# A change to a kernel

A Trainium2 kernel in raw Bass. Each change is traced through the code before it is run; then its result is given, and at the end why.

## The inputs

From the reference program:

~~~python
kernel_name = 'mk_recurrent_d1_jaxref_r2_9564ea'
_drawn_inputs = setup_inputs
def setup_inputs(seed: int=0):
    np.random.seed(seed)
    _w = jnp.asarray
    def _L0_attn_setup():
        import jax, jax.numpy as jnp
        import numpy as np
        D_MODEL = 1024
        N_HEADS = 16
        HEAD_DIM = D_MODEL // N_HEADS
        SCALE = HEAD_DIM ** (-0.5)
        key = jax.random.key(seed)
        ks = jax.random.split(key, 9)
        B, L, D = (4, 2048, D_MODEL)
        s = 1.0 / np.sqrt(D)
        inp = {'x': jax.random.normal(ks[0], (B, L, D), dtype=jnp.float32)}
        inp['Wq'] = jax.random.normal(ks[1], (D, D), dtype=jnp.float32) * s
        inp['bq'] = jnp.zeros((D,), dtype=jnp.float32)
        inp['Wk'] = jax.random.normal(ks[2], (D, D), dtype=jnp.float32) * s
        inp['bk'] = jnp.zeros((D,), dtype=jnp.float32)
        inp['Wv'] = jax.random.normal(ks[3], (D, D), dtype=jnp.float32) * s
        inp['bv'] = jnp.zeros((D,), dtype=jnp.float32)
        inp['Wo'] = jax.random.normal(ks[4], (D, D), dtype=jnp.float32) * s
        inp['bo'] = jnp.zeros((D,), dtype=jnp.float32)
        return inp
    _L0_attn_in = _L0_attn_setup()
    def _L0_ffn_setup():
        import jax, jax.numpy as jnp
        import numpy as np
        E = 8
        K = 2
        CAP = 256
        H = 1024
        F = 4096
        key = jax.random.key(seed)
        ks = jax.random.split(key, 6)
        inp = {'hidden_states': jax.random.normal(ks[0], (2, 512, H), jnp.float32), 'router_w': jax.random.normal(ks[1], (E, H), jnp.float32) * (0.01 / np.sqrt(H)), 'w1': jax.random.normal(ks[2], (F, H), jnp.float32) * (1.0 / np.sqrt(H)), 'b1': jax.random.normal(ks[3], (F,), jnp.float32) * 0.01, 'w2': jax.random.normal(ks[4], (H, F), jnp.float32) * (1.0 / np.sqrt(F)), 'b2': jax.random.normal(ks[5], (H,), jnp.float32) * 0.01}
        return inp
    _L0_ffn_in = _L0_ffn_setup()
    _d = {'L0_attn_x': _L0_attn_in['x'], 'L0_attn_Wq': _L0_attn_in['Wq'], 'L0_attn_bq': _L0_attn_in['bq'], 'L0_attn_Wk': _L0_attn_in['Wk'], 'L0_attn_bk': _L0_attn_in['bk'], 'L0_attn_Wv': _L0_attn_in['Wv'], 'L0_attn_bv': _L0_attn_in['bv'], 'L0_attn_Wo': _L0_attn_in['Wo'], 'L0_attn_bo': _L0_attn_in['bo'], 'L0_ffn_router_w': _L0_ffn_in['router_w'], 'L0_ffn_w1': _L0_ffn_in['w1'], 'L0_ffn_b1': _L0_ffn_in['b1'], 'L0_ffn_w2': _L0_ffn_in['w2'], 'L0_ffn_b2': _L0_ffn_in['b2']}
    _x0 = _d['L0_attn_x']
    _d['L0_attn_x'] = jax.random.normal(jax.random.fold_in(jax.random.key(seed), 1), (4, 1024, 1024), dtype=_x0.dtype)
    del _x0
    return _d
def setup_inputs(seed=0):
    import zlib
    import numpy as np
    out = dict(_drawn_inputs(seed))
    spreads = {'L0_attn_bq': (0.0, 0.432),
     'L0_attn_bk': (0.0, 0.333),
     'L0_attn_bv': (0.0, 0.1),
     'L0_attn_bo': (0.0, 2.0)}
    factors = {'L0_ffn_b1': 8.0, 'L0_ffn_b2': 8.0}
    for name, (base, spread) in spreads.items():
        noise = np.random.default_rng([zlib.crc32(name.encode()), seed]).standard_normal(out[name].shape)
        drawn = base * np.exp(spread * noise) if base else spread * noise
        out[name] = jnp.asarray(drawn.astype(out[name].dtype))
    for name, factor in factors.items():
        out[name] = (out[name] * factor).astype(out[name].dtype)
    return out
~~~

## The kernel

This version passes the check below. Parts that the changes do not touch are left out, as marked.

~~~python
from contextlib import ExitStack
import numpy as np
import concourse.bass as bass
from concourse import mybir
F32 = mybir.dt.float32
F16 = mybir.dt.float16
I32 = mybir.dt.int32
U32 = mybir.dt.uint32
ALU = mybir.AluOpType
ACT = mybir.ActivationFunctionType
AX = mybir.AxisListType
ds = bass.ds
P = 128
TOKENS, D, F = 4096, 1024, 4096
# ... lines 15 to 23 left out
SLOTS = EXPERTS * CAPACITY
SLOT_TILES = SLOTS // P
BLOCK = 512
# ... lines 27 to 29 left out
GF = 512
ATT_GROUPS, FFN_GROUPS = D // GF, F // GF
GROUPS = ATT_GROUPS + FFN_GROUPS
# ... lines 33 to 43 left out
A_OF = {1: "11", 2: "12", 3: "S4", 4: "22", 5: "S1", 6: "S2", 7: "S3"}
B_OF = {1: "11", 2: "21", 3: "22", 4: "T4", 5: "T1", 6: "T2", 7: "T3"}
A_NAMES = ("11", "12", "S2", "S1", "S4", "S3", "22")
# ... lines 47 to 64 left out
def build(nc, x, x_t, w_kv, router, w_up, w_down, b_k, b_v, b_q, b_o, b_1, b_2, out):
# ... lines 66 to 76 left out
    with ExitStack() as ctx:
# ... lines 78 to 84 left out
        def part(at, n):
            at += 16
            return arena[:, at * 1024:at * 1024 + n * 1024]
# ... lines 88 to 127 left out
        UP_AT = {"11": 0, "12": 1, "22": 2, "S1": 0, "S4": 1, "S2": 2, "S3": 3}
# ... lines 129 to 133 left out
        def stored(eng, units):
            for u in range(3):
                last = [i for i in range(units) if i % 3 == u][-1:]
                for i in last:
                    eng.wait_ge(sum_stored[u], 16 * (i // 3 + 1))
        G_STAGE = {"11": 0, "12": 1, "S4": 1, "22": 2, "21": 3, "S3": 3, "S2": 4, "S1": 5}
# ... lines 140 to 150 left out
        def table(at, name_dims, **dims):
            n = int(np.prod(list(dims.values())))
            at += 1024 * CH
            return xnT_f[:, at:at + n].rearrange(name_dims, **dims)
# ... lines 155 to 177 left out
        before = xnT_f[:, 13568:13568 + P // 2].bitcast(F16)
# ... lines 179 to 242 left out
        x_filled = sem("x_filled")
        sums_done, sums_stored = sem("sums_done"), sem("sums_stored")
        xsum_done, xsum_hi, xsum_lo = sem("xsum_done"), sem("xsum_hi"), sem("xsum_lo")
        x11_saved, xraw_saved, xsum_saved = sem("x11_saved"), sem("xraw_saved"), sem("xsum_saved")
        x_loaded = [sem(f"x_loaded{j}") for j in range(7)]
        up_loaded, down_loaded = [sem(f"up_loaded{u}") for u in range(US)], [sem(f"down_loaded{u}") for u in range(DS)]
        up_hi, down_hi = sem("up_hi"), sem("down_hi")
        up_w, down_w = [sem(f"up_w{j}") for j in range(7)], [sem(f"down_w{j}") for j in range(7)]
        up_saved, down_saved = [sem(f"up_saved{j}") for j in range(7)], [sem(f"down_saved{j}") for j in range(7)]
        up_done, copy_ready, quad_sum, hidden = sem("up_done"), sem("copy_ready"), sem("quad_sum"), sem("hidden")
        kvq_loaded = [sem(f"kvq_loaded{f}") for f in range(KQ)]
        phi_ready, ctx_ready = sem("phi_ready"), sem("ctx_ready")
        g_sum, g_hi, g_lo = sem("g_sum"), sem("g_hi"), sem("g_lo")
        down_done, down_added = sem("down_done"), sem("down_added")
        row_loaded, s_stored = sem("row_loaded"), sem("s_stored")
        copied = sem("copied")
        gate_ready, fin_ready = sem("gate_ready"), sem("fin_ready")
        fs_loaded = [sem(f"fs_loaded{i}") for i in range(HALF_TILES)]
        fin_stored = [sem(f"fin_stored{i}") for i in range(PAIRS)]
        block = ctx.enter_context(nc.Block())
        INV_XW = 1.0 / (XS * WS)
        INV_XM = 1.0 / (XS * WM)
        def is_attention(n):
            return n % GROUPS >= FFN_GROUPS
        def attention_quad(k):
            return 4 * (k // (2 * GROUPS)) + k % (2 * GROUPS) - 2 * FFN_GROUPS
        def in_line(k):
            return k % 2 == 1 or k // 2 % GROUPS == 0
        def made(k):
            return ("11", "22", "12", "S2", "S1", "S4", "S3") if in_line(k) else DOWN_A_ORDER
        DOWN_A_ORDER = tuple(DOWN_A)
        def made_count(k, name):
            return 7 * k + made(k).index(name) + 1
        def ended_before(k):
            return k - 1 if k % (2 * GROUPS) and (k % 2 == 0 or k % (2 * GROUPS) == 1) else None
        def f_chunk(k, name):
            w = k // 2 % GROUPS
            w = w if w < FFN_GROUPS else w - FFN_GROUPS
            return 4 * w + 2 * (name[1] == "2") + k % 2
        def slots(k, name):
            at = (k // (2 * GROUPS)) * 2 * BLOCK + (name[0] == "2") * BLOCK
            return slice(at, at + BLOCK)
        def downs_under(n):
            if n % GROUPS == GROUPS - 2:
                return {3: (0,), 4: (1,), 5: (2,), 6: (3,)}
            return {3: (0,), 5: (1,)}
        def downs_in(k):
            if k == 0:
                return 0, (0, 1)
            if k % 2 and k < 2 * GROUPS:
                return (k - 1) // 2, {2 * GROUPS - 1: (4, 5, 6), 2 * GROUPS - 3: ()}.get(k, (2, 3))
            if k == 2 * GROUPS - 2:
# ... lines 295 to 301 stand in the diff
            return 14 * LAST + 14 * (t // 2) + 2 * j + t % 2
        LAST_TILES = (0, 1, 4, 5, 2, 3, 6, 7)
        def chain_bank(k):
            return out_bank(k % 2)
        def other_bank(k):
            return out_bank(1 - k % 2)
        P7_BANK, P4_BANK = out_bank(2), out_bank(3)
        def scores(u):
            return bank[2][0:EXPERTS + 1, u * BLOCK:(u + 1) * BLOCK]
        def by_token(u):
            n = (BLOCK // P) * (EXPERTS + 1)
            return bank[0][:, u * BLOCK:u * BLOCK + n].rearrange("p (t e) -> p t e", e=EXPERTS + 1)
        TRANSPOSED, KEPT = (bank[1], bank[3]), (bank[2], bank[3])
        def all_chunks(pair):
            return pair[:, :].rearrange("p (c t) -> p c t", c=CH)
        WKV_BEHIND = ((), (), (0,), (1, 2), (3, 4), (5, 6, 7, 8), (9, 10, 11), (12, 13, 14, 15))
        def read_selected(copy, u, s, pair, at, signal):
            c = slice(4 * (s % 2), 4 * (s % 2) + 4)
            both = bank[pair][:, :].rearrange("p (c w t) -> p c w t", c=4, w=2)
            copy(xT[u][:, s // 2, c, :], both[:, :, 0, :])
            copy(xnT[:, s // 2, c, at], both[:, :, 1, :]).then_inc(signal, 1)
        @block.sync
        def _(sp):
            sp.dma_start(rw_f[:, :, 0:EXPERTS], router).then_inc(router_loaded, 16)
            def load_xt(b, half):
                if b >= 2:
                    sp.wait_ge(scores_done if half else xt_half, b - 1)
                c = slice(CH // 2 * half, CH // 2 * (half + 1))
                sp.dma_start(xt_in[b % 2][:, c, :], x_t[b][:, c, :]).then_inc((xt_late if half else xt_loaded)[b % 2], 16)
            def load_wkv(q):
                if q >= WL:
                    sp.wait_ge(wkv_ready, q - WL + 1)
                sp.dma_start(kv_stage[q], w_kv[q]).then_inc(wkv_loaded[q % WL], 16)
            sp.dma_start(xt_in[0][:, 0:2, :], x_t[0][:, 0:2, :]).then_inc(xt_first, 16)
            sp.dma_start(xt_in[0][:, 2:4, :], x_t[0][:, 2:4, :]).then_inc(xt_loaded[0], 16)
            load_xt(0, 1)
            load_xt(1, 0)
            load_xt(1, 1)
            for u in range(2):
                sp.dma_start(x_in[u], x_tiles[u]).then_inc(kx_loaded[u], 16)
            load_wkv(0)
            for b, weights in ((2, (1, 2)), (3, (3, 4)), (4, (5, 6)), (5, (7, 8)), (6, (9, 10, 11)), (7, (12, 13, 14, 15))):
                for half in range(2):
                    load_xt(b, half)
                    for q in weights[half::2]:
                        load_wkv(q)
            sp.wait_ge(wkv_ready, SOON + 1)
            sp.dma_start(bk_row, b_k.to_broadcast((P, D))).then_inc(rows_loaded, 16)
            sp.wait_ge(wkv_ready, SOON + 2)
            sp.dma_start(bv_row, b_v.to_broadcast((P, D))).then_inc(v_row_loaded, 16)
            sp.dma_start(bq_c[:, :], b_q).then_inc(biases_loaded, 16)
            sp.dma_start(b1_c[:, :], b_1).then_inc(biases_loaded, 16)
# ... lines 354 to 357 left out
            def tile(t, u):
# ... lines 359 to 361 left out
                at = sp.value_load(start_i[0:1, ds(t, 1)], min_val=0, max_val=SLOTS)
# ... lines 363 to 366 left out
                sp.dma_start(win_dram[:, :, ds(at, P)], window[u]).then_inc(win_stored, 16)
# ... lines 368 to 396 left out
            def save_down(n, products):
                for j in products:
                    sp.wait_ge(down_w[j], 16 * (n + 1))
                    sp.dma_start(down_dram[n, j], down_ring[:, j]).then_inc(down_saved[j], 16)
                    if 7 * n + j + DS < 7 * GROUPS:
                        load_down_op(7 * n + j + DS)
# ... lines 403 to 418 left out
            sp.wait_ge(stage_act, 4 * pairs + 2)
            sp.wait_ge(stage_dve, 6 * pairs + 2)
            for c, at, n in ((0, 0, BLOCK), (4, 0, 2 * BLOCK)):
                for h in (HI, LO):
                    sp.dma_start(xraw_dram[c // 4][:, h, :, 0:n], xnT[:, h, c:c + 4, 2 * BLOCK + at:2 * BLOCK + at + n])\
                      .then_inc(xraw_saved if c else x11_saved, 16)
            sp.wait_ge(sums_done, 1)
            last = 2 * pairs
            at = sp.value_load(start_i[0:1, ds(last, 1)], min_val=0, max_val=SLOTS)
            sp.wait_ge(win_ready, last + 2)
            sp.wait_ge(win_stored, 16 * last + 32)
            apart(sp)
            sp.dma_start(win_dram[:, :, ds(at, P)], window[0]).then_inc(sums_stored, 16)
            load_up_op(US - 1)
            save_up(0, range(7))
            def save_x_sum(i, name):
                sp.wait_ge(xsum_lo, 16)
                sp.dma_start(xop_dram[X_NAMES.index(name)], t_stage[:, i]).then_inc(xsum_saved, 16)
            for d in range(DS):
                load_down_op(d)
            save_up(1, range(5))
            save_x_sum(0, "T1")
            save_down(0, (0,))
            save_up(1, (5,))
            save_down(0, (1,))
            save_up(1, (6,))
            save_x_sum(1, "T3")
            save_up(2, range(5))
            save_x_sum(2, "T4")
            save_down(0, (2,))
            save_up(2, (5,))
            save_down(0, (3,))
            save_up(2, (6,))
            save_x_sum(3, "T2")
            load_row(b_2)
            save_down(0, (4, 5, 6))
            for n in range(GROUPS - 1):
                for j in range(7):
                    save_up(2 * n + 3, (j,))
                    save_down(n + 1, downs_under(n).get(j, ()))
                if n == 0:
                    sp.wait_ge(down_added, 10)
                    load_row(b_o)
                if n == GROUPS - 3:
                    save_up(2 * n + 4, range(7))
                    save_down(n + 1, (2, 3, 4, 5, 6))
                elif n < GROUPS - 2:
                    save_up(2 * n + 4, (0, 1, 2))
                    save_down(n + 1, (2,))
                    save_up(2 * n + 4, (3, 4, 5))
                    save_down(n + 1, (3,))
# ... lines 470 to 476 stand in the diff
                    sp.wait_ge(xsum_saved, 64)
                    sp.wait_ge(x11_saved, 32)
                    sp.wait_ge(xraw_saved, 32)
                name = B_OF[UP[j]]
                c, s = X_AT[name]
                for h in (HI, LO):
                    src = (xop_dram[X_NAMES.index(name), :, h] if name[0] == "T"
                           else xraw_dram[c // 4][:, h, :, s:s + BLOCK])
# ... lines 485 to 490 stand in the diff
            load_row(b_2)
            for j in range(7):
                sp.wait_ge(down_saved[j], 16 * GROUPS)
            load_down(GROUPS)
            n0, k0 = GROUPS, 2 * GROUPS
            load_up(k0 + 1)
            load_up(k0 + 2)
            for n in range(n0, STEPS):
                if n < STEPS - 1:
                    load_up(2 * n + 3)
                    load_down(n + 1)
                    if n == n0:
                        load_row(b_o)
                    if n < STEPS - 2:
                        load_up(2 * n + 4)
                else:
                    sp.wait_ge(up_done, 7 * QUADS)
                    sp.wait_ge(s_stored, 128)
                    load_s(1, range(PAIRS))
            for i in range(HALF_TILES):
                sp.wait_ge(fs_loaded[i], 32)
        @block.gpsimd
        def _(pool):
            ch = Chain(pool, pool_consts)
            nc.gpsimd.memset(ones[:, :], 1.0)
            nc.gpsimd.memset(ones_f, 1.0)
            nc.gpsimd.memset(rw_f[:, :, EXPERTS:EXPERTS + 1], 1.0)
            nc.gpsimd.memset(zero_c[:, :], 0.0)
            nc.gpsimd.memset(nident[:, :], 0.0)
            nc.gpsimd.memset(rstd_t[:, :], 0.0)
            nc.gpsimd.memset(rank[:, TILES:TILES + 2], 0.0)
            nc.gpsimd.memset(rank_kept[:, TILES:TILES + 2], -1.0)
            nc.gpsimd.memset(run_mask[:, :, :], 1.0)
            nc.gpsimd.memset(go_on[:, :], 1.0)
            nc.gpsimd.iota(iota_i, [[1, P]], base=0, channel_multiplier=0)
            nc.gpsimd.iota(meta[:, :, 0], [[P, TILES]], base=0, channel_multiplier=1)
            nc.gpsimd.memset(meta_s[:, :, 0], NO_ROW)
            nc.gpsimd.memset(meta_s[:, :, 1], 0)
            ch.link(nc.gpsimd.memset(ident[:, :], 0.0))
            for t in range(0, TILES + 2, SEQ_TILES):
                nc.gpsimd.memset(go_on[:, t:t + 1], 0.0)
            nc.gpsimd.memset(run_mask[:, :, 0:1], 0.0)
            nc.gpsimd.affine_select(out=before[:, :], in_=ones[:, :], pattern=[[1, P]], compare_op=ALU.is_gt,
                                    fill=0.0, base=0, channel_multiplier=-1)
            ch.link(nc.gpsimd.affine_select(out=ident[:, :], in_=ident[:, :], pattern=[[-1, P]],
                                            compare_op=ALU.not_equal, fill=1.0, base=0,
                                            channel_multiplier=1))
            nc.gpsimd.affine_select(out=nident[:, :], in_=nident[:, :], pattern=[[-1, P]],
                                    compare_op=ALU.not_equal, fill=-1.0, base=0, channel_multiplier=1)
            for u in range(2):
                last = nc.gpsimd.tensor_copy(select[u][:, 0, :], ident[:, :])
            last.then_inc(const_ready, 1)
# ... lines 543 to 597 left out
            for i, n in enumerate((0, 1, 2, 3, 4, 5, 6, 8)):
                if n > FFN_GROUPS - 1:
                    save_s(FFN_GROUPS - 1, FIRST_SUMS + LAST_SUMS)
# ... lines 601 to 625 left out
            save_s(GROUPS + FFN_GROUPS - 1, FIRST_SUMS + LAST_SUMS)
# ... lines 627 to 635 left out
        def _(act):
# ... lines 637 to 669 left out
            with act.Fori(0, tails) as n:
                at = nc.s_assert_within(kept + n * P, 0, SLOTS)
                apart(act)
                act.dma_start(win_dram[:, :, ds(at, P)], zeros).then_inc(tail_stored, 16)
            def zero_columns():
                with act.Fori(0, tails) as n:
                    at = nc.s_assert_within(kept + n * P, 0, SLOTS)
                    for h in (HI, LO):
                        copy(xnT[:, h, 0:4, ds(at, P)], zero_c[:, :].unsqueeze(2).to_broadcast((P, 4, P)))
                copy(act_scratch[:, :], zero_c[:, :]).then_inc(x_filled, 1)
                act.wait_ge(x_filled, 1)
            def tile(t, u, first=False):
# ... lines 682 to 689 left out
                at = act.value_load(start_i[0:1, ds(t + 2, 1)], min_val=0, max_val=SLOTS)
                for s in (0, 2):
                    act.wait_ge(stage_done, 5 * t + 4 + 1 + s + 1)
                    apart(act)
                    read_selected(copy, 1 - u, s, 2 + (u + 1 + s) % 2, ds(at, P), stage_act)
# ... lines 695 to 729 left out
            def high_down(n, j):
                d = 7 * n + j
                act.wait_ge(down_loaded[d % DS], 16 * (d // DS + 1))
                if n:
                    act.wait_ge(down_done, 28 * (n - 1) + 4 * j + 4)
                    act.wait_ge(down_saved[j], 16 * n)
                elif j == 4:
                    stored(act, len(UNITS))
                nc.scalar.activation(down_ring[:, j, :, HI, :], down_stage[d % DS].rearrange("p (c n) -> p c n", c=2),
                                     ACT.Copy, scale=WM).then_inc(down_hi, 1)
# ... lines 740 to 754 left out
            KVQS = [(k, i) for k in range(QUADS) if is_attention(k // 2) for i in range(4)]
# ... lines 756 to 763 left out
            def value(k, i):
                name = VALUES[i]
                if name == "21":
                    act.wait_ge(up_done, 7 * k + UP.index(3) + 1)
                    if k:
                        act.wait_ge(g_lo, made_count(k - 1, "S3"))
# ... lines 770 to 774 left out
                if is_attention(k // 2):
                    a = 4 * attention_quad(k) + i
                    to = ("S2", "S1")[i % 2]
# ... lines 778 to 786 left out
                    if a % KVQ_HALF and ahead // KVQ_HALF == a // KVQ_HALF:
                        load_kvq(ahead)
                else:
                    nc.scalar.activation(g_block(name), src, ACT.Gelu, bias=b1_c[:, col:col + 1], scale=INV_XM)\
                      .then_inc(hidden, 1)
            def high_g(k, name):
                n = k // 2
                if name[0] == "S":
                    act.wait_ge(g_sum, 4 * k + ("S3", "S2", "S4", "S1").index(name) + 1)
                elif is_attention(n):
                    act.wait_ge(ctx_ready, 4 * attention_quad(k) + VALUES.index(name) + 1)
                else:
                    act.wait_ge(hidden, 4 * k + VALUES.index(name) + 1)
                if n:
                    act.wait_ge(down_done, 28 * n if in_line(k) else 28 * (n - 1) + 4 * DOWN_A.index(name) + 4)
                nc.scalar.activation(g_ops[:, A_NAMES.index(name), k % 2, HI, :], g_block(name), ACT.Copy,
                                     scale=CS if is_attention(n) else HS).then_inc(g_hi, 1)
            def gate(half, i):
                act.wait_ge(meta_loaded, 16)
                act.wait_ge(fs_loaded[i], 16 * (half + 1))
                nc.scalar.activation(fs(i, half), fs(i, half), ACT.Silu,
                                     scale=meta_s[:, HALF_TILES * half + i, 1:2].bitcast(F32)).then_inc(gate_ready, 1)
            def gate_weights():
                act.wait_ge(scaled, 1)
                nc.scalar.activation(logits[:, :, :], logits[:, :, :], ACT.Exp)
                nc.scalar.activation(prob[:, :, :], prob[:, :, :], ACT.Exp).then_inc(probs_ready, 1)
            for i in range(16):
                high_x_sum(i)
                if i == 1:
                    gate_weights()
            act.wait_ge(x11_saved, 32)
            for i in range(16, 32):
                if i == 24:
                    act.wait_ge(xraw_saved, 32)
                high_x_sum(i)
                if i >= 20 and i % 2 == 0 and i < 30:
                    high_up(0, (i - 20) // 2)
            act.wait_ge(xsum_done, 32)
            for j in (5, 6):
                high_up(0, j)
            def quad(k):
                half, e = k // (2 * GROUPS), ended_before(k)
                ups = half == 0 and (k == 0 or k % 2 == 1 and k < 2 * GROUPS - 1)
                m, downs = downs_in(k)
                keep_p1(k)
                finishing = k == 2 * GROUPS + 1
                if finishing:
                    for i in range(PAIRS):
                        gate(0, i)
                    keep_p16(k)
                if e is not None:
                    for name in ("S2", "S1", "S4", "S3"):
# ... lines 839 to 845 stand in the diff
                value(k, 0)
                if ups:
                    high_up(k + 1, 1)
                if not before and not finishing:
                    keep_p16(k)
                if ups:
                    high_up(k + 1, 2)
                for j in downs[:-3]:
                    high_down(m, j)
                if in_line(k):
                    high_g(k, "11")
                if ups:
                    high_up(k + 1, 3)
                keep_p165(k)
                for j in downs[-3:-2]:
                    high_down(m, j)
                value(k, 1)
                if ups:
# ... lines 864 to 870 stand in the diff
                    high_up(k + 1, 5)
                if late:
                    value(k, 3)
                if in_line(k):
# ... lines 875 to 881 stand in the diff
                if k == 2 * GROUPS + 2:
                    for i in range(PAIRS, HALF_TILES):
                        gate(0, i)
                if k % (2 * GROUPS) == 2 * FFN_GROUPS - 2:
                    if half == 0:
                        act.wait_ge(sums_stored, 16)
                        act.wait_ge(xsum_done, 24)
                        act.wait_ge(meta_ready, 1)
                    for a in range(KQ):
                        load_kvq(KVQ_HALF * half + a)
            def down(n):
                half = n // GROUPS
                last = n % GROUPS == GROUPS - 1
# ... lines 895 to 907 stand in the diff
                        for i in downs_under(n).get(j, ()):
                            high_down(n + 1, i)
            for half in range(HALVES):
                n0 = half * GROUPS
                quad(2 * n0)
                quad(2 * n0 + 1)
                for n in range(n0, n0 + GROUPS):
                    if n < n0 + GROUPS - 1:
                        quad(2 * n + 2)
                    down(n)
                    if n < n0 + GROUPS - 1:
                        quad(2 * n + 3)
            for i in LAST_TILES:
                gate(1, i)
        @block.vector
        def _(dve):
            scratch = [small[:, 0, n:n + 1] for n in range(TILES)]
            for i, (s, n) in enumerate(((logits_read, 2), (proj_read, 4), (win_stored, 32), (tail_stored, 16),
                         (kv_ready, 2), (stage_dve, 2))):
                nc.vector.memset(scratch[i], 0.0).then_inc(s, n)
            dve.wait_ge(const_ready, 1)
            nc.vector.tensor_copy(iota[:, :], iota_i)
            nc.vector.tensor_copy(ident_f, ident[:, 0:EXPERTS + 1]).then_inc(ident_ready, 1)
            own = Chain(dve, dve_route)
            dve.wait_ge(sums_w_done, 1)
            own.link(nc.vector.tensor_scalar(rw_sum[:, :], bank[3][:, 0:EXPERTS], -1.0 / D, None, ALU.mult))
            def stats_x(u, n, loaded):
                dve.wait_ge(kx_loaded[u], loaded)
                for half in range(2):
                    ins = nc.vector.bn_stats(bn[u][:, half, :], x_in[u][:, half * 512:(half + 1) * 512])
                ins.then_inc(stats_ready, 1)
                dve.wait_ge(stats_ready, n)
                apart(dve)
                nc.vector.bn_aggr(mv[u][:, :], bn[u][:, :, :].rearrange("p a b -> p (a b)")).then_inc(var_ready, 1)
                v, h, a, y = (root[u][:, i:i + 1] for i in range(4))
                dve.wait_ge(var_ready, n)
                apart(dve)
                nc.vector.tensor_scalar(v, mv[u][:, 1:2], EPS, None, ALU.add).then_inc(root_step, 1)
                dve.wait_ge(root_step, 8 * n - 7)
                apart(dve)
                nc.vector.tensor_scalar(h, v, -0.5, None, ALU.mult).then_inc(root_step, 1)
                nc.vector.tensor_scalar(y.bitcast(I32), v.bitcast(I32), -0.5, 1597463007.0, ALU.mult, ALU.add)\
                  .then_inc(root_step, 1)
                for i in range(3):
                    dve.wait_ge(root_step, 8 * n - 5 + 2 * i)
                    apart(dve)
                    nc.vector.scalar_tensor_tensor(a, y, h, y, ALU.mult, ALU.mult).then_inc(root_step, 1)
                    dve.wait_ge(root_step, 8 * n - 4 + 2 * i)
                    apart(dve)
                    last = i == 2
                    nc.vector.scalar_tensor_tensor(rstd[u][:, :] if last else y, a, 1.5, y, ALU.add, ALU.mult)\
                      .then_inc(rstd_ready if last else root_step, 1)
# ... lines 960 to 1070 left out
            def zero_columns():
# ... lines 1072 to 1074 left out
                with dve.Fori(0, tails) as n:
                    at = nc.s_assert_within(kept + n * P, 0, SLOTS)
                    for h in (HI, LO):
                        nc.vector.tensor_copy(xnT[:, h, 4:8, ds(at, P)],
# ... lines 1079 to 1094 left out
            def tile(t, u, g, first=False):
# ... lines 1096 to 1100 left out
                def read_odd(s):
                    dve.wait_ge(stage_done, 5 * t + 4 + 1 + s + 1)
                    read_selected(nc.vector.tensor_copy, 1 - u, s, 2 + (u + 1 + s) % 2, ds(at, P), stage_dve)
                read_k(0)
                sums(u, t, 5 * t + 4)
                at = dve.value_load(start_i[0:1, ds(t + 2, 1)], min_val=0, max_val=SLOTS)
# ... lines 1107 to 1158 left out
            last = 2 * pairs
            sums(0, last, 10 * pairs + 4)
# ... lines 1161 to 1172 left out
            def low_down(n, j):
                d = 7 * n + j
                dve.wait_ge(down_hi, d + 1)
                nc.vector.scalar_tensor_tensor(down_ring[:, j, :, LO, :], down_stage[d % DS].rearrange("p (c n) -> p c n", c=2),
                                               WM, down_ring[:, j, :, HI, :], ALU.mult, ALU.subtract).then_inc(down_w[j], 16)
# ... lines 1178 to 1202 left out
            def p167(k):
                dve.wait_ge(up_done, 7 * k + UP.index(7) + 1)
                dve.wait_ge(copy_ready, 3 * k + 2)
                if k:
                    dve.wait_ge(g_lo, made_count(k - 1, "S4"))
# ... lines 1208 to 1215 left out
            def phi(k, i):
                v = g_block(VALUES[i])
                dve.wait_ge(hidden, 4 * k + i + 1)
                nc.vector.scalar_tensor_tensor(v, g_block(("S2", "S1")[i % 2]), 1.0, v, ALU.min, ALU.add).then_inc(phi_ready, 1)
# ... lines 1220 to 1226 left out
            def context(k, i):
                if is_attention(k // 2):
                    phi(k, i)
                    times_sums(k, i)
            def value_ready(k, name):
                i = VALUES.index(name) + 1
                if is_attention(k // 2):
# ... lines 1234 to 1236 left out
            def s3(k):
                value_ready(k, "21")
                nc.vector.tensor_tensor(g_block("S3"), g_block("11"), g_block("21"), ALU.subtract).then_inc(g_sum, 1)
            def s2(k):
                dve.wait_ge(g_sum, 4 * k + 1)
                nc.vector.tensor_tensor(g_block("S2"), g_block("22"), g_block("S3"), ALU.subtract).then_inc(g_sum, 1)
            def s4(k):
                dve.wait_ge(g_sum, 4 * k + 2)
                dve.wait_ge(g_lo, made_count(k, "12"))
                nc.vector.tensor_tensor(g_block("S4"), g_block("12"), g_block("S2"), ALU.subtract).then_inc(g_sum, 1)
            def s1(k):
                nc.vector.tensor_tensor(g_block("S1"), g_block("S2"), g_block("11"), ALU.add).then_inc(g_sum, 1)
            def low_g(k, name):
                dve.wait_ge(g_hi, made_count(k, name))
                to = g_ops[:, A_NAMES.index(name), k % 2, :, :]
                nc.vector.scalar_tensor_tensor(to[:, LO, :], g_block(name), CS if is_attention(k // 2) else HS,
                                               to[:, HI, :], ALU.mult, ALU.subtract).then_inc(g_lo, 1)
            def add_down(n, j, h):
                dve.wait_ge(down_done, 28 * n + 4 * j + 2 * h + 2)
                half, w, c = n // GROUPS, n % GROUPS, DOWN_INTO[j]
                to = acc[:, 2 * h:2 * h + 2, c, :]
                src = bank[2 + h][:, :].rearrange("p (t e) -> p t e", t=2)
                if w in (0, FFN_GROUPS) and j in (0, 2, 3, 4):
                    if w:
                        dve.wait_ge(s_stored, 64 * half + 64)
                    elif half == 0:
                        dve.wait_ge(xsum_saved, 64)
                    else:
                        dve.wait_ge(fin_ready, PAIRS if c < 2 else HALF_TILES)
                    dve.wait_ge(row_loaded, 32 * half + (32 if w else 16))
                    scale = 1.0 / ((CS if w else HS) * WM)
                    bias = b_row[:, (c % 2) * BLOCK:(c % 2 + 1) * BLOCK].unsqueeze(1).to_broadcast((P, 2, BLOCK))
                    ins = nc.vector.scalar_tensor_tensor(to, src, scale, bias, ALU.mult, ALU.add)
                else:
                    dve.wait_ge(down_added, 14 * n + 2 * j + h - 1)
                    scale = 1.0 / ((CS if is_attention(n) else HS) * WM)
                    ins = nc.vector.scalar_tensor_tensor(to, src, scale, to, ALU.mult, ALU.add)
                ins.then_inc(down_added, 1)
            def last_add(j, t):
                dve.wait_ge(down_done, 14 * LAST + last_at(j, t) + 1)
                dve.wait_ge(down_added, last_at(j, t) - 1 if j else 14 * LAST)
                to = acc[:, t, DOWN_INTO[j], :]
                nc.vector.scalar_tensor_tensor(to, bank[2 + t // 2][:, (t % 2) * BLOCK:(t % 2 + 1) * BLOCK], 1.0 / (CS * WM),
                                               to, ALU.mult, ALU.add).then_inc(down_added, 1)
            def result(half, i):
                if half:
                    dve.wait_ge(gate_ready, HALF_TILES + LAST_TILES.index(i) + 1)
                    dve.wait_ge(down_added, last_at(6 if i >= PAIRS else 4, i % PAIRS) + 1)
                else:
                    dve.wait_ge(gate_ready, i + 1)
                    dve.wait_ge(down_added, 14 * (GROUPS - 1) + (14 if i >= PAIRS else 10))
                row = acc[:, i % PAIRS, 2 * (i // PAIRS):2 * (i // PAIRS) + 2, :].rearrange("p c e -> p (c e)")
                nc.vector.tensor_tensor(fs(i, half), fs(i, half), row, ALU.mult).then_inc(fin_ready, 1)
            def quad(k):
# ... lines 1291 to 1297 stand in the diff
                    s4(e)
                    s1(e)
                    low_g(e, "S2")
                    low_g(e, "S1")
                c11(k)
                if e is not None:
                    low_g(e, "S4")
                    low_g(e, "S3")
                if ups:
                    low_up(k + 1, 0)
                context(k, 0)
                if ups:
                    low_up(k + 1, 1)
                p167(k)
                finishing = k == 2 * GROUPS + 1
                if finishing:
                    result(0, 0)
                if ups:
                    low_up(k + 1, 2)
                for j in downs[:-3]:
                    low_down(m, j)
                if in_line(k):
                    low_g(k, "11")
                if ups:
                    low_up(k + 1, 3)
                c22(k)
                if finishing:
                    result(0, 1)
                for j in downs[-3:-2]:
                    low_down(m, j)
                context(k, 1)
                if ups:
                    low_up(k + 1, 4)
                c21(k)
                if finishing:
# ... lines 1333 to 1339 stand in the diff
                    low_up(k + 1, 5)
                if not last:
                    context(k, 3)
                if finishing:
# ... lines 1344 to 1350 stand in the diff
            def down(n):
                half = n // GROUPS
                last = n % GROUPS == GROUPS - 1
                k = 2 * n + 2
                ups = half == 0 and not last
                for j in range(7):
                    add_down(n, j, 0)
                    low = {3: (0, 1), 4: (2, 3), 5: (4,), 6: (5,)}.get(j, ()) if n == GROUPS else (j - 1,) if j else ()
                    for i in () if last else low:
                        low_g(k, DOWN_A[i])
                        if i == 0:
                            s4(k)
                            s1(k)
                    add_down(n, j, 1)
# ... lines 1365 to 1372 stand in the diff
                    if ups:
                        low_up(2 * n + 3, j)
                        for i in downs_under(n).get(j, ()):
                            low_down(n + 1, i)
                if not last:
                    low_g(k, DOWN_A[6])
            def last_down(n):
                half, e = n // GROUPS, 2 * n + 1
                phi(e, 3)
                for at in range(14):
                    if half:
                        j, h = at % 7, at // 7
# ... lines 1385 to 1390 stand in the diff
                        if at == 0:
# ... lines 1392 to 1408 stand in the diff
            for half in range(HALVES):
                n0 = half * GROUPS
                quad(2 * n0)
                quad(2 * n0 + 1)
                for n in range(n0, n0 + GROUPS):
                    if n < n0 + GROUPS - 1:
                        quad(2 * n + 2)
                        down(n)
                        quad(2 * n + 3)
                    else:
                        last_down(n)
        @block.tensor
        def _(pe):
            mm = nc.tensor.matmul
            pe.wait_ge(const_ready, 1)
            pe.wait_ge(router_loaded, 16)
            for c in range(CH):
                ins = mm(bank[3][:, 0:EXPERTS], ones_f, rw_f[:, c, 0:EXPERTS], start=(c == 0), stop=(c == CH - 1))
            ins.then_inc(sums_w_done, 1)
            pe.wait_ge(ident_ready, 1)
            def scores_by_expert(u, chunks):
                for c in chunks:
                    ins = mm(scores(u), rw_f[:, c, :], xt_in[u][:, c, :], start=(c == 0), stop=(c == CH - 1))
                return ins
            def second_half(u, loaded, chunks):
                pe.wait_ge(xt_late[u], 16 * loaded)
                return scores_by_expert(u, chunks)
            def scores_by_token(u, b):
                pe.wait_ge(scores_read, b + 1)
                pe.wait_ge(logits_read, b + 1)
                for i in range(BLOCK // P):
                    ins = mm(by_token(u)[:, i, :],
                             by_expert[u][0:EXPERTS + 1, i * P:(i + 1) * P], ident_f[0:EXPERTS + 1, :],
                             start=True, stop=True)
                ins.then_inc(logits_done, 1)
            def block_scores(u, b, loaded):
                pe.wait_ge(xt_loaded[u], 16 * loaded)
                scores_by_expert(u, range(CH // 4))
                scores_by_token(1 - u, b - 1)
                scores_by_expert(u, range(CH // 4, CH // 2)).then_inc(xt_half, 1)
            pe.wait_ge(xt_first, 16)
            scores_by_expert(0, range(CH // 4))
            pe.wait_ge(xt_loaded[0], 16)
            scores_by_expert(0, range(CH // 4, CH // 2)).then_inc(xt_half, 1)
            second_half(0, 1, range(CH // 2, CH)).then_inc(scores_done, 1)
            with pe.Fori(0, TOKEN_BLOCKS // 2 - 1) as g:
                for u in (1, 0):
                    block_scores(u, 2 * g + 2 - u, g + 2 - u)
                    second_half(u, g + 2 - u, range(CH // 2, CH)).then_inc(scores_done, 1)
            block_scores(1, TOKEN_BLOCKS - 1, TOKEN_BLOCKS // 2)
            second_half(1, TOKEN_BLOCKS // 2, range(CH // 2, CH - 2))
# ... lines 1460 to 1569 left out
            def x_sum_product(i):
# ... lines 1571 to 1575 left out
                for m, (name, plus) in enumerate(terms):
                    cc, at = (0 if name[0] == "1" else 4) + c, 2 * BLOCK * half + (BLOCK if name[1] == "2" else 0)
                    for h in (HI, LO):
                        ins = mm(out_bank(2 * c + b), (ident if plus else nident)[:, :], xnT[:, h, cc, at:at + BLOCK],
# ... lines 1580 to 1641 left out
            def down(n):
                ends = n % GROUPS == GROUPS - 1
                if ends:
                    first_chunks(n)
                for j in range(7):
                    pe.wait_ge(down_w[j], 16 * (n + 1))
                    pe.wait_ge(g_lo, made_count(2 * n + 1, DOWN_A[j]))
                    for t in range(PAIRS):
# ... lines 1650 to 1652 left out
                        down_tile(n, j, t, (1,) if ends and j == 0 else (0, 1))
# ... lines 1654 to 1709 left out
~~~

## The check

Each version is built for the chip and then run in the instruction-level simulator with its race detector on. The run must end, and the outputs must be finite and agree with the reference within bounds. A version can fail by a data race, a semaphore race, a deadlock, NaN or inf, wrong values, a read of memory that it has not written, or a refusal by the build. The simulator fills memory that was never written with NaN and refuses most reads of bytes that still belong to an earlier tile. The race detector takes semaphore waits and drains, with what follows from them, as order. Queue order serves between TensorE's matmuls and transposes, except in the row-tile case below; on another engine it does not order a compute instruction's write after an earlier compute instruction's read, whatever the distance. It also counts as data races, when nothing orders them, two engines on one PSUM bank and 32-partition quadrant, reads included; two matmuls from different row tiles of one tiling mode into one bank and quadrant; and two Pool instructions in which different Q7 cores both read or both write the same 16 partitions, the cores being counted from each operand's start partition. A wait on an engine's compute instruction covers its earlier compute instructions. Most reads of SBUF or PSUM bytes last written under another tensor's name are refused, padding included.

## Change 1, to the kernel above

~~~diff
--- before.py
+++ after.py
@@ -295,7 +295,7 @@
                 return k // 2 - 1, (2, 3, 4, 5, 6)
             return k // 2 - 1, (4, 5, 6) if 0 < k < 2 * GROUPS else ()
         def behind_adds(k):
-            return is_attention(k // 2) and k < 2 * GROUPS
+            return {2 * FFN_GROUPS: (6,), 2 * GROUPS - 2: (5, 6), 2 * GROUPS - 1: (5, 6)}.get(k, ())
         VALUES = ("11", "22", "12", "21")
         LAST = STEPS - 1
         def last_at(j, t):
@@ -470,7 +470,7 @@
                     save_up(2 * n + 4, (6,))
                     save_down(n + 1, (4, 5, 6))
                 else:
-                    save_down(n + 1, (4, 5, 6))
+                    save_down(n + 1, (4,))
             for j in range(7):
                 sp.wait_ge(up_done, 7 * (2 * GROUPS - 1) + j + 1)
                 if j == 0:
@@ -485,6 +485,7 @@
                     sp.dma_start(x_op(name)[:, h], src).then_inc(x_loaded[j], 16)
                 sp.wait_ge(up_saved[j], 16 * 2 * GROUPS)
                 sp.dma_start(up_ring(j), up_dram[0, j]).then_inc(up_w[j], 16)
+            save_down(GROUPS - 1, (5, 6))
             sp.wait_ge(s_stored, 64)
             load_s(0, range(PAIRS))
             sp.wait_ge(down_added, 14 * (GROUPS - 1))
@@ -839,7 +840,7 @@
                         high_g(e, name)
                 if ups:
                     high_up(k + 1, 0)
-                late, ends = is_attention(k // 2), k == 2 * GROUPS - 1
+                late = is_attention(k // 2)
                 before = late or k and is_attention((k - 1) // 2)
                 if before:
                     keep_p16(k)
@@ -864,7 +865,7 @@
                     high_up(k + 1, 4)
                 if in_line(k):
                     high_g(k, "22")
-                for j in () if ends else downs[-2:-1]:
+                for j in set(downs[-2:-1]) - set(behind_adds(k)):
                     high_down(m, j)
                 value(k, 2)
                 if ups:
@@ -875,7 +876,7 @@
                     high_g(k, "12")
                 if not late:
                     value(k, 3)
-                for j in downs[-2:] if ends else () if behind_adds(k) else downs[-1:]:
+                for j in set(downs[-1:]) - set(behind_adds(k)):
                     high_down(m, j)
                 if ups:
                     high_up(k + 1, 6)
@@ -895,13 +896,15 @@
                 k = 2 * n + 2
                 ups = half == 0 and not last
                 if last:
+                    for i in behind_adds(2 * n + 1):
+                        high_down(n, i)
                     high_g(2 * n + 1, "S2")
                     for name in ("S1", "S4", "S3"):
                         high_g(2 * n + 1, name)
-                if half == 0 and not last and behind_adds(k):
-                    high_down(n, 6)
                 for j in range(7):
                     if not last:
+                        for i in behind_adds(k)[j:j + 1]:
+                            high_down(n, i)
                         high_g(k, DOWN_A[j])
                     if ups:
                         high_up(2 * n + 3, j)
@@ -1291,7 +1294,7 @@
                 half, e = k // (2 * GROUPS), ended_before(k)
                 ups = half == 0 and (k == 0 or k % 2 == 1 and k < 2 * GROUPS - 1)
                 m, downs = downs_in(k)
-                ends, last = k == 2 * GROUPS - 1, k % (2 * GROUPS) == 2 * GROUPS - 1
+                last = k % (2 * GROUPS) == 2 * GROUPS - 1
                 if e is not None:
                     s3(e)
                     s2(e)
@@ -1333,7 +1336,7 @@
                     result(0, 2)
                 if in_line(k):
                     low_g(k, "22")
-                for j in () if ends else downs[-2:-1]:
+                for j in set(downs[-2:-1]) - set(behind_adds(k)):
                     low_down(m, j)
                 context(k, 2)
                 if ups:
@@ -1344,7 +1347,7 @@
                     result(0, 3)
                 if in_line(k):
                     low_g(k, "12")
-                for j in () if ends or behind_adds(k) else downs[-1:]:
+                for j in set(downs[-1:]) - set(behind_adds(k)):
                     low_down(m, j)
                 if ups:
                     low_up(k + 1, 6)
@@ -1365,8 +1368,8 @@
                     if n == GROUPS and j < 2:
                         for i in range(PAIRS + 2 * j, PAIRS + 2 * j + 2):
                             result(0, i)
-                    if j == 0 and half == 0 and behind_adds(k):
-                        low_down(n, 6)
+                    for i in behind_adds(k)[j:j + 1]:
+                        low_down(n, i)
                     if j == (2 if n == GROUPS else 0) and not last:
                         s3(k)
                         s2(k)
@@ -1385,6 +1388,8 @@
                         last_add(j, 2 * h)
                         if at == 0:
                             times_sums(e, 3)
+                        if at == 1:
+                            low_g(e, "S2")
                         last_add(j, 2 * h + 1)
                     else:
                         j, h = at // 2, at % 2
@@ -1392,17 +1397,20 @@
                             times_sums(e, 3)
                             s3(e)
                         add_down(n, j, h)
-                        for i in {5: (5,), 7: (6,)}.get(at, ()):
+                        for i in behind_adds(e)[at - 4:at - 3] if at >= 4 else ():
                             low_down(n, i)
                     if at == 0:
                         if half:
                             s3(e)
                         s2(e)
-                        low_g(e, "S2")
+                    elif at == 1:
+                        if not half:
+                            low_g(e, "S2")
                         s4(e)
                         s1(e)
+                        low_g(e, "S1")
                     elif at < 4:
-                        low_g(e, ("S1", "S4", "S3")[at - 1])
+                        low_g(e, ("S4", "S3")[at - 2])
                     if half:
                         for i in {5: (0,), 6: (1,), 7: (4,), 8: (5,), 11: (2,), 12: (3,), 13: (6, 7)}.get(at, ()):
                             result(half, i)
~~~

### Trace

1. Hunks in order.
 - `behind_adds(k)` becomes a tuple of down products: 16→(6,), 18→(5, 6), 19→(5, 6), otherwise ().
 - SP: `save_down(GROUPS - 1, (4, 5, 6))` is split. 4 stays, and (5, 6) moves behind the loop of `x_op` and `up_ring` loads. It touches `down_ring`, `down_dram`, `down_w`, `down_saved`.
 - ACT `quad`: `ends` goes, and two `high_down` places subtract `behind_adds(k)`.
 - ACT `down`: the deferred `high_down` calls go before "S2" when `last`, otherwise one per j before `high_g`.
 - DVE `quad` and `down`: the same pattern for `low_down`.
 - DVE `last_down`: `low_g(e, "S2")`, `s4(e)` and `s1(e)` move from at 0 to at 1 (`g_lo`, `g_ops`, `g_sum`), and `low_down` moves from at 5 and 7 to at 4 and 5.

2. Constants: D = 1024, F = 4096 and GF = 512 give ATT_GROUPS 2, FFN_GROUPS 8, GROUPS 10. The keys are therefore 16, 18 and 19. The old predicate was true for 16 to 19. For k = 17, `downs_in` gives (), so both slices are empty and the missing key loses nothing. For k ≥ 20 the result is (), and every slice of it is (). `set(downs[-2:-1]) - set(...)` holds at most one element, so set order cannot matter.

3. Is each down product converted exactly once, in d order? `low_down` waits `down_hi, d + 1`, so ACT must produce them in that order.
 - k = 16: m = 7, downs (4, 5, 6). 4 and 5 are in the quad, and `down(7)` at j = 0 does (7, 6). Then `downs_under(7)` gives (8, 0) and (8, 1) at j = 3 and 5.
 - k = 18: m = 8, downs (2, 3, 4, 5, 6). `[:-3]` gives 2, 3; `[-3:-2]` gives 4; 5 and 6 are removed. `down(8)` does (8, 5) at j = 0 and (8, 6) at j = 1, then (9, 0) to (9, 3) at j = 3 to 6.
 - k = 19: m = 9, downs (4, 5, 6). 4 is in the quad; 5 and 6 come at the start of ACT `down(9)`.
 - DVE: `behind_adds(k)[j:j+1]` with k = 18 gives 5 at j = 0 and 6 at j = 1. In `last_down`, e = 19, `[at-4:at-3]` gives 5 at at = 4 and 6 at at = 5, and () after.
 The order is d = 61, 62, 63 to 66, 67, 68, 69 on both engines. The seven per group are complete.

4. Does deferring (8, 5) starve a neighbour? PE `down(8)` first needs `down_w[5]` at j = 5. DVE supplies it after `add_down(8, 0, 1)`, which of the products of `down(8)` needs only product 0. (8, 6) follows `add_down(8, 1, 1)`, which needs product 1. On ACT, `high_down(8, 5)` waits `down_done` ≥ 28·7 + 24 = 220, which belongs to `down(7)`, and `down_saved[5]` ≥ 128. Neither depends on `down(8)`. It closes.

5. Does SP stall? At n = 7 it runs `save_up(18, range(7))`, then `save_down(8, (2, 3, 4, 5, 6))`, now held until DVE reaches j = 1 of `down(8)`. Next is `save_up(19, (0,))`. The only dependence of `high_up(19, j)` on SP is its staged load and the saves of quad 18. `load_up_op` runs US ahead but its call inside `save_up` is left out. Even at depth 1, `high_up(19, 1)` needs `save_up(19, 0)`, hence `down_w[6]`; ACT issues `high_down(8, 6)` ahead of `high_up(19, 1)`, and DVE issues `low_up(19, 0)` and `low_down(8, 6)` ahead of `low_up(19, 1)`. No cycle at any depth.

6. Group 9 on ACT. The old code ran `high_down` 5 and 6 after "12" in `quad(19)`. `ups` is false for 19 and the remaining conditions (k = 22, k % 20 = 14) are false, so the next instructions were `down(9)`'s "S2". The new place gives the same ACT sequence. The load of d = 69 is issued by `save_down` of 69 − DS; for DS ≥ 2 that is (9, 4) or earlier, still ahead of the loop on SP. With DS = 1 the old order would already have cycled: `high_down(9, 6)` before "S2", with `low_down(9, 5)` later on DVE. So DS ≥ 2 and the loads arrive.

7. SP's moved save. Did the loop rely on `down_w[6]` ≥ 160 for order? The destinations are `x_op(name)` and `up_ring(j)`. The first waits `up_done` 7·19 + j + 1, the read by quad 19's product j; names in `B_OF` are distinct per product. The second also waits `up_saved[j]` ≥ 320, so the save of quad 19 has landed. Sources wait `xsum_saved`, `x11_saved`, `xraw_saved` at j = 0. These regions are live operands of quad 19 throughout half 0, so they cannot be the stage slots which the pending `low_down(9, 5)` reads at that time. The loop waits on nothing in `down(9)`, so the save is reached, and the later `down_saved[j]` ≥ 16·10 = 160 still gets all its increments before `load_down(GROUPS)` overwrites the ring.

8. Half 0, `last_down(9)`: can `add_down(9, 0, 1)` at at = 1 now wait on "S2", which follows it? PE product 0 waits `g_lo` for `DOWN_A[0]`; the dictionary is left out. In DVE `down`, `s4(k)` directly follows `low_g(k, DOWN_A[0])` and waits `made_count(k, "12")`, where `made(k)` is the `DOWN_A` order. That can be met only if "12" is index 0. For k = 19 it is third in `made` and done in `quad(19)`. No cycle.

9. Half 1 is sharper: at at = 1, `last_add(1, 0)` now precedes `low_g(e, "S2")`. If product 1 used "S2", DVE would wait for PE and PE for DVE. `add_down` initialises columns at j in (0, 2, 3, 4), four blocks, so j = 1 adds to a block already begun, which is that of j = 0. "12" is product 2, whose block is C11 = P1 + P2; so j = 1 is P1, operand "11", made in `quad(39)`. That is an inference from printed lines, and it closes the suspicion. After at = 1 both S2 and S1 are made, as in the old code, and S4 and S3 stay at at = 2 and 3. Later products therefore meet the same state.

10. Counts and races for the moved sums. Order of `low_g`: S2, S1, S4, S3, matching `made(39)` and ACT's calls. `low_g(e, "S1")` waits `g_hi`, which waits `g_sum` 4k + 4, raised by `s1` just before. `s4` still waits `g_sum` 4k + 2 and `g_lo` for "12" before overwriting that stage; `s1`, behind that wait, is ordered after the phi read of the "S1" stage. The `low_g` of S2 only reads `g_block("S2")`, which `s2(e)` writes at at = 0 and which neither `s4(e)` nor `s1(e)` writes. A VectorE read after write without a semaphore is unsafe by the Trainium skill's VectorE page; here each reader has such a wait.

11. `low_down(9, 5)` at at = 4: it needs `down_hi` ≥ 69, raised before "S2" on ACT, and PE product 5 needs it only for `add_down` at at = 10. Its ring write is ordered after PE's `down(8)` read and the save through `high_down`'s two waits. No PSUM access changes place relative to its own waits: `add_down` and `last_add` keep their waits and order. The removed name `ends` has no remaining use in the printed ACT and DVE `quad` bodies.

12. Weighing: no fault is found. The riskiest new order is `last_add(1, 0)` ahead of `low_g(e, "S2")` in half 1, closed by `j in (0, 2, 3, 4)` with "12" first. The riskiest moved access is the late save, closed by `up_done`, `up_saved[j]` and the later `down_saved` waits. The remaining uncertainty lies in the left-out `first_chunks` and placement lines. The forecast is a pass.

Verdict before the run: it passes the check (chance of passing: 86 in 100).

### Result

The version passed the check.

## Why change 1 passed

A near version deadlocked:

~~~text
DeadlockException: Deadlock detected!
simulate(): machine quiescent with 40 timeline(s) still parked — deadlock:
  core 0 I-1318: parked on SemWait { wait: SyncWait { sync_type: semaphore, id: 210, ant_name: Some("down_w6"), wait_mode: sem_ge_imm, wait_value: Some(128), wait_reg: None }, receive_overhead_ns: 0 }
  core 0 I-14276: parked on SemWait { wait: SyncWait { sync_type: semaphore, id: 238, ant_name: Some("down_added"), wait_mode: sem_ge_imm, wait_value: Some(107), wait_reg: None }, receive_overhead_ns: 29 }
~~~

From that version to this one:

~~~diff
--- before.py
+++ after.py
@@ -904,5 +904,5 @@
                 for j in range(7):
                     if not last:
-                        for i in behind_adds(2 * n)[j:j + 1]:
+                        for i in behind_adds(k)[j:j + 1]:
                             high_down(n, i)
                         high_g(k, DOWN_A[j])
@@ -1369,5 +1369,5 @@
                         for i in range(PAIRS + 2 * j, PAIRS + 2 * j + 2):
                             result(0, i)
-                    for i in behind_adds(2 * n)[j:j + 1]:
+                    for i in behind_adds(k)[j:j + 1]:
                         low_down(n, i)
                     if j == (2 if n == GROUPS else 0) and not last:
~~~

The riskiest point is the hand-over between `quad(k)` and the following `down`. For even k, `quad(k)` skips the products in `behind_adds(k)` belonging to group m = k // 2 - 1, so `down(n)`, where `k = 2 * n + 2`, must make exactly those. `for i in behind_adds(k)[j:j + 1]:`, on both ACT and DVE, does so: quad 16 leaves (7, 6) to `down(7)`, and quad 18 leaves (8, 5) and (8, 6) to `down(8)`.

The near version asked `behind_adds(2 * n)`. For n = 7 that is `behind_adds(14)`, which is (), so product (7, 6) was never converted. `down_w[6]` then stopped at 16 · 7 = 112, and SP's `sp.wait_ge(down_w[j], 16 * (n + 1))` for n = 7 wants 128, as the message prints.

The second wait fits too, though its engine is not named. With one `down_hi` increment missing, `low_down(8, 0)` waits for 57. ACT has raised at most 56 by then and reaches (8, 1) only at j = 5. DVE therefore likely stops at j = 3 of `down(7)`, after 98 + 8 = 106 adds, so a waiter for 107 parks. The rule comes from the code: every skipped product must be made once, in the order of d.

On a chip. No chip run of this version is shown, and a pass in the simulator leaves that open.

The trace in hindsight. Step 3 decided it: its hand count of products 61 to 69, and (7, 6) before them, is what the near version broke. Step 8 is false in "the dictionary is left out": `DOWN_A.index(name)` and `DOWN_A[j]` show a sequence; its finding that "12" comes first stands. Step 9's product order is inferred, and steps 5 and 7 rest on left-out bodies and placements (`load_up_op`, `high_up`, the stage slots). The pass settles for the simulator that no deadlock or reported race arises there; it does not prove the layout that step 7 assumed. The other recounted waits, 220, 128, 320 and 160, agree with the code.

To carry over. When work is moved from one phase to a later one through a shared predicate, check that both phases call it with the same index, and count each item once and in the order its semaphore expects.
